# Top-token selection, causal rotary attention and top-2 expert feed-forward layer

A Trainium2 kernel in raw Bass, and a series of changes to it. Each change is traced through the code, then its result is given.

The kernel scores and ranks 750 tokens in each of 4 batches, scatters them in rank order to `sorted_d`, and runs causal rotary attention on the first 525, with PSUM units alternating between two `slots`. A gate then picks two experts per token, and gpsimd scatters the rows into `disp_d`, grouped by expert in 40 tiles of 128 rows. In the tile loop the sync queue loads `x_tile`, the tensor engine transposes and multiplies through `slots` and `o_ps`, and the scalar and vector engines share the copies out of PSUM. The vector engine adds the bias into one of two halves of `y_tile`, the sync queue stores that half to `res_d`, and gpsimd gathers the rows for the final weighted sum. Every handover between queues is ordered by explicit semaphores, mostly counting ones such as `y_out_ready` and `y_out`.

## The inputs

The reference program's inputs, by name, type and shape:

~~~text
x: float32 [4, 750, 192]
L0_tok_gamma: float32 [192]
L0_tok_beta: float32 [192]
L0_tok_w: float32 [192]
L0_tok_b: float32 [1]
L0_attn_Wq: float32 [192, 192]
L0_attn_Wk: float32 [192, 192]
L0_attn_Wv: float32 [192, 192]
L0_attn_Wproj: float32 [192, 192]
L0_ffn_Wg: float32 [192, 8]
L0_ffn_W1: float32 [8, 192, 768]
L0_ffn_b1: float32 [8, 768]
L0_ffn_W2: float32 [8, 768, 192]
L0_ffn_b2: float32 [8, 192]
~~~

## The kernel

This version passes the check below. Parts that the changes do not touch are left out, as marked.

~~~python
from contextlib import ExitStack
import numpy as np
import concourse.bass as bass
from concourse import mybir
F32 = mybir.dt.float32
BF16 = mybir.dt.bfloat16
I32 = mybir.dt.int32
U32 = mybir.dt.uint32
ALU = mybir.AluOpType
ACT = mybir.ActivationFunctionType
AX = mybir.AxisListType
B, N, D = 4, 750, 192
KEEP = int(N * 0.7)
HEADS, HD = 12, 16
E, F = 8, 768
TIN, NIN = 125, 6
TOK, NT = 105, 5
C = D // 2
HALF = HD // 2
P = 128
NTA = B * NT
ROWS = B * KEEP
TILES = (2 * ROWS + E * (P - 1)) // P
LN_EPS = 1e-5
DEN_EPS = 1e-6
S0 = 115
PIECES = [(0, S0, KEEP - S0, 0), (1, 128, KEEP - 128, 410), (0, 0, S0, 807),
          (2, 256, KEEP - 256, 922), (3, 384, KEEP - 384, 1191)]
RUN = 1332
RUN0 = 512 - (KEEP - S0)
TAIL = KEEP - 512
# ... lines 32 to 35 left out
SCORE_SCALE = 1.0 / HD ** 0.5
Q_BLOCKS = [0, 0, 0, 1, 1, 1, 2, 2]
K_BLOCKS = [0, 1, 2, 0, 1, 2, 0, 1]
# ... lines 39 to 71 left out
SLOTTED = ("rank", "xT", "q", "k", "v", "tail", "head", "oT", "yT", "proj", "zT", "logit")
def build_program(nc, x, gamma, beta, w, b_score, wqT, wkT, wvT, wpT, wg, w1, b1, w2, b2,
# ... lines 74 to 84 left out
    with ctx:
        def sb(name, shape, dt=F32):
            return ctx.enter_context(nc.sbuf_tensor(name, shape, dt))
        def dram(name, shape, dt=F32):
            return nc.dram_tensor(name, shape, dt, kind="Internal").ap()
        def sem(name):
            return ctx.enter_context(nc.semaphore(name))
# ... lines 92 to 117 left out
        def stack(par, qk):
            at = par * 12288 + qk * stack_w
            return arena[:, at:at + stack_w].bitcast(BF16)
# ... lines 121 to 143 left out
        def tiny(parts_, *dims, dt=F32):
            n = int(np.prod(dims))
            v = small[0:parts_, used[0]:used[0] + n]
            used[0] += n
            assert used[0] <= 640
            if dt is not F32:
                v = v.bitcast(dt)
            if len(dims) == 2:
                v = v.rearrange("p (a b) -> p a b", a=dims[0])
            return v
# ... lines 154 to 174 left out
        def late(*dims, dt=F32):
            n = int(np.prod(dims))
            v = sq[0:TOK, 0, :][:, rused[0]:rused[0] + n] if rused[0] + n <= RUN else None
            rused[0] += n
            if dt is not F32:
                v = v.bitcast(dt)
            if len(dims) == 2:
                v = v.rearrange("p (a b) -> p a b", a=dims[0])
            return v
# ... lines 184 to 197 left out
        base = r20[:, 496:496 + E]
        tile_cmp = r20[:, 512:512 + TILES * E].rearrange("p (t e) -> p t e", e=E)
        eid_f = r20[:, 832:832 + TILES]
        eid = r20[:, 880:880 + TILES].bitcast(I32)
        posf = late(NTA, E)
        slots = [ctx.enter_context(nc.psum_tensor(f"slot{i}", [P, 1536], F32)) for i in range(2)]
        o_ps = ctx.enter_context(nc.psum_tensor("o_ps", [P, 1024], F32))
        def slot(u):
            return slots[unit_of[u] % 2]
        x_in = [sem(f"x_in{b}") for b in range(B)]
        row_in, w_in, zero_set, zero_out = sem("row_in"), sem("w_in"), sem("zero_set"), sem("zero_out")
        const_set, vec_step = sem("const_set"), sem("vec_step")
        diag_ready, idx_ready = sem("diag_ready"), sem("idx_ready")
        scattered = [sem(f"scattered{b}") for b in range(B)]
        x_loaded, h_loaded = ([sem(f"{n}{b}") for b in range(B)] for n in ("x_loaded", "h_loaded"))
        psum_full, slot_free = sem("psum_full"), [sem("slot_free0"), sem("slot_free1")]
        xT_ready, rope_mul, rotated, hi_ready, rest_ready, mid_ready, parts_ready = (
            sem("xT_ready"), sem("rope_mul"), sem("rotated"), sem("hi_ready"), sem("rest_ready"),
            sem("mid_ready"), sem("parts_ready"))
        parts_out, stack_in = sem("parts_out"), [sem("stack_in0"), sem("stack_in1")]
        v_ready, sq_ready, cub_ready, masked, sig_ready = (
            sem("v_ready"), sem("sq_ready"), sem("cub_ready"), sem("masked"), sem("sig_ready"))
        sq_used = sem("sq_used")
        pool_step = sem("pool_step")
        av_done, o_ready, y_ready, yT_ready, z_ready, zT_ready = (
            sem("av_done"), sem("o_ready"), sem("y_ready"), sem("yT_ready"), sem("z_ready"), sem("zT_ready"))
        w1_in, w2_in, b2_in = sem("w1_in"), sem("w2_in"), sem("b2_in")
        hot_ready, prefix_ready, pos_ready, dispatched = (
            sem("hot_ready"), sem("prefix_ready"), sem("pos_ready"), sem("dispatched"))
        ones_row = sem("ones_row")
        tile_in = [sem(f"tile_in{i}") for i in range(2)]
        tT_full, tT_ready, hid_full, hid_a, hid_b = (
            sem("tT_full"), sem("tT_ready"), sem("hid_full"), sem("hid_a"), sem("hid_b"))
        hT_full, hT_a, hT_b, y_full, y_out_ready = (
            sem("hT_full"), sem("hT_a"), sem("hT_b"), sem("y_full"), sem("y_out_ready"))
        y_out = [sem(f"y_out{i}") for i in range(2)]
        gathered, out_ready, out_done = sem("gathered"), sem("out_ready"), sem("out_done")
        def free_before(u):
            n = unit_of[u]
            return n % 2, n // 2
        def take_slot(eng, u):
            s, k = free_before(u)
            if k:
                eng.wait_ge(slot_free[s], k)
        def full(eng, u):
            eng.wait_ge(psum_full, unit_of[u] + 1)
        block = ctx.enter_context(nc.Block())
        @block.sync
        def _(sp):
# ... lines 247 to 253 left out
            for dst, src in ((wqk_sb[:, 0], wqT), (wqk_sb[:, 1], wkT), (wv_sb, wvT), (wp_sb[:, :, :], wpT),
                             (wg_sb[:, :, :], wg.rearrange("(c p) e -> p c e", c=2)), (cos_sb, rope_cos),
                             (sin_sb, rope_sin), (count_sb[:, :], count.rearrange("(a d) -> a d", a=1).broadcast_to([P, TILES]))):
                sp.dma_start(dst, src).then_inc(w_in, 16)
            sp.wait_ge(zero_set, 1)
            disp_flat = disp_d.rearrange("(p r) d -> p (r d)", p=P)
            for i in range(TILES * D // 1280):
                sp.dma_start(disp_flat[:, 1280 * i:1280 * (i + 1)], zeros).then_inc(zero_out, 16)
            def load_sorted(b):
                sp.wait_ge(scattered[b], 16 * NIN)
                rows = sorted_d[N * b:N * b + KEEP, :].rearrange("(t p) d -> p t d", p=TOK)
                if b:
                    sp.wait_ge(psum_full, unit_of[("xT", b - 1)] + 1)
                sp.dma_start(x_sorted[:, :, :], rows[:, :, D:2 * D]).then_inc(x_loaded[b], 16)
                sp.dma_start(hres[:, NT * b:NT * (b + 1), :], rows[:, :, 0:D]).then_inc(h_loaded[b], 16)
            def stack_parts(m):
                b, qk = m // 2, m % 2
                sp.wait_ge(parts_ready, m + 1)
                sp.dma_start(parts_d[b, qk].rearrange("(a m) s -> m a s", a=6),
                             parts.rearrange("p a b s -> p (a b) s")).then_inc(parts_out, 16)
                sp.wait_ge(parts_out, 16 * (m + 1))
                if b >= 2 and qk == 0:
                    sp.wait_ge(psum_full, unit_of[("head", b - 2, HEADS - 1)] + 1)
                rows = parts_d[b, qk].rearrange("m s -> (m s)").rearrange("(r x) -> r x", r=3 * HD)
                st = stack(b % 2, qk)
                for i, part in enumerate((Q_BLOCKS, K_BLOCKS)[qk]):
                    sp.dma_start(st[HD * i:HD * (i + 1), :], rows[HD * part:HD * (part + 1), :]).then_inc(stack_in[b % 2], 16)
            load_sorted(0)
            stack_parts(0)
# ... lines 283 to 291 left out
            sp.wait_ge(psum_full, unit_of[("head", B - 1, HEADS - 1)] + 1)
            for e in range(E):
                sp.dma_start(w2_sb.rearrange("p (e k d) -> p e k d", e=E, k=6)[:, e],
                             w2[e].rearrange("(k p) d -> p k d", k=6)).then_inc(w2_in, 16)
            sp.wait_ge(av_done, 3 * B)
            sp.dma_start(b2_bc, b2.rearrange("(a e) d -> a (e d)", a=1).broadcast_to([P, E * D])).then_inc(b2_in, 16)
            sp.wait_ge(dispatched, 16 * 2 * NTA)
            def load_tile(par, row):
                sp.dma_start(x_tile[:, par, :], disp_d[bass.ds(row, P), :]).then_inc(tile_in[par], 16)
            for par in range(2):
                sp.sem_inc(y_out[par], 16)
            load_tile(0, 0)
            load_tile(1, P)
            with sp.Fori(0, TILES // 2 - 1) as j:
                for par in range(2):
                    sp.wait_ge(tT_full, 2 * j + par + 1)
                    load_tile(par, (2 * j + par + 2) * P)
                    sp.wait_ge(y_out_ready, 2 * j + par + 2)
                    sp.dma_start(res_d[bass.ds((2 * j + par) * P, P), :], y_tile[:, par, :]).then_inc(y_out[par], 16)
            for par in range(2):
                sp.wait_ge(y_out_ready, TILES + par)
                sp.dma_start(res_d[(TILES - 2 + par) * P:(TILES - 1 + par) * P, :], y_tile[:, par, :]).then_inc(y_out[par], 16)
            for b in range(B):
                sp.wait_ge(out_ready, b + 1)
                sp.dma_start(out[b].rearrange("(t p) d -> p t d", p=TOK), z[:, NT * b:NT * (b + 1), :]).then_inc(out_done, 16)
            sp.wait_ge(out_done, 16 * B)
        @block.gpsimd
        def _(g):
            step = [0]
            def link(ins):
                ins.then_inc(pool_step, 1)
                step[0] += 1
                g.wait_ge(pool_step, step[0])
# ... lines 325 to 333 left out
            link(g.affine_select(out=before[:, :], in_=before[:, :], compare_op=ALU.is_gt, fill=0.0, base=0,
                                 pattern=[[1, TOK]], channel_multiplier=-1))
            g.sem_inc(const_set, 1)
            for b in range(B):
                g.wait_ge(idx_ready, b + 1)
                for t in range(NIN * b, NIN * (b + 1)):
                    g.indirect_dma_start(sorted_d, bass.IndirectOffsetOnAxis(idx[0:TIN, t:t + 1], 0),
                                         xn[:, t, :], None).then_inc(scattered[b], 16)
            def rotate(m):
                g.wait_ge(rope_mul, m + 1)
                if m:
                    g.wait_ge(parts_out, 16 * m)
                g.tensor_tensor(rot[:, 0, :], rot_c[:, 0, :], rot_s[:, 1, :], ALU.subtract)
                g.tensor_tensor(rot[:, 1, :], rot_s[:, 0, :], rot_c[:, 1, :], ALU.add).then_inc(rotated, 1)
            def rest(m):
                g.wait_ge(hi_ready, m + 1)
                g.tensor_tensor(rot, rot, parts[:, 0], ALU.subtract).then_inc(rest_ready, 1)
            def low(m):
                g.wait_ge(mid_ready, m + 1)
                g.wait_ge(rest_ready, m + 1)
                g.tensor_tensor(parts[:, 2], rot, parts[:, 1], ALU.subtract).then_inc(parts_ready, 1)
            def mask(ap, first, groups=None, stride=1):
                pat = ([groups] if groups else []) + [[1, ap.shape[-1]]]
                return g.affine_select(out=ap, in_=ap, compare_op=ALU.is_ge, fill=-1e12, base=first,
                                       pattern=pat, channel_multiplier=-1)
            for u in plan:
# ... lines 360 to 364 left out
                elif u[0] in ("tail", "head"):
                    n = nonlinear_of[u]
                    g.wait_ge(cub_ready, n + 1)
                    c = cub[:, n % 2, :]
                    if u[0] == "tail":
                        mask(c[0:TAIL, 0:HEADS * TAIL].rearrange("p (h s) -> p h s", h=HEADS), 0, [0, HEADS]).then_inc(masked, 1)
                    else:
                        mask(c[:, 807:807 + S0], 0)
                        mask(c[:, 0:P - S0], S0)
                        mask(c[:, 410:410 + P], 0)
                        mask(c[:, 922:922 + P], 0)
                        mask(c[:, 1191:1191 + P], 0).then_inc(masked, 1)
            g.wait_ge(zero_out, 16 * (TILES * D // 1280))
            g.wait_ge(pos_ready, 1)
            for t in range(NTA):
                for pos in (pos1, pos2):
                    g.indirect_dma_start(disp_d, bass.IndirectOffsetOnAxis(pos[:, t:t + 1], 0),
                                         z[:, t, :], None).then_inc(dispatched, 16)
            for par in range(2):
                g.wait_ge(y_out[par], 16 * (TILES // 2 + 1))
            for t in range(NTA):
                for dst, pos in ((y1_g, pos1), (y2_g, pos2)):
                    g.indirect_dma_start(dst[:, t, :], None, res_d,
                                         bass.IndirectOffsetOnAxis(pos[:, t:t + 1], 0)).then_inc(gathered, 16)
        @block.scalar
        def _(act):
            def evacuate_T(u, dst, ready):
                full(act, u)
                s = slot(u)
                act.activation(dst[:, 0, 0:4 * TOK], s[0:C, 0:4 * TOK], ACT.Copy)
                act.activation(dst[:, 1, 0:4 * TOK], s[0:C, 512:512 + 4 * TOK], ACT.Copy)
                act.activation(dst[:, :, 4 * TOK:KEEP], s[0:C, 1024:1024 + 2 * TOK].rearrange("p (c s) -> p c s", c=2),
                               ACT.Copy).then_inc(ready, 1)
                act.wait_ge(ready, count_of[u[0]])
                act.sem_inc(slot_free[free_before(u)[0]], 1)
            count_of = {}
            pending = []
            def sigmoids():
# ... lines 403 to 409 left out
                if u[0] == "tail":
# ... lines 411 to 413 left out
                    dst = [g_tail[:, i].rearrange("p h s -> p (h s)") for i in range(2)]
                else:
                    q = 3 * b + u[2] // 4
                    if q:
# ... lines 418 to 421 left out
                act.activation(dst[1], src, ACT.Sigmoid, scale=2 * K1 * D3 * SCORE_SCALE).then_inc(sig_ready, 1)
            act.wait_ge(zero_out, 16 * (TILES * D // 1280))
            for b in range(B):
                act.wait_ge(scattered[b], 16 * NIN)
            for u in plan:
                kind = u[0]
                count_of[kind] = count_of.get(kind, 0) + 1
                if kind == "xT":
                    if u[1]:
                        full(act, ("v", u[1] - 1))
                    evacuate_T(u, xT, xT_ready)
                elif kind == "zT":
                    evacuate_T(u, yT, zT_ready)
                elif kind == "yT":
                    if u[1]:
                        full(act, ("logit", u[1] - 1))
                    evacuate_T(u, yT, yT_ready)
                elif kind == "q" or kind == "k":
                    m = 2 * u[1] + (kind == "k")
                    act.wait_ge(rotated, m + 1)
                    if m:
                        act.wait_ge(parts_out, 16 * m)
# ... lines 444 to 446 left out
                elif kind == "v":
# ... lines 448 to 460 left out
                    act.wait_ge(v_ready, u[1] + 1)
                    act.sem_inc(slot_free[free_before(u)[0]], 1)
                elif kind in ("tail", "head"):
                    n = nonlinear_of[u]
# ... lines 465 to 468 left out
                    if kind == "tail":
                        act.activation(sq[0:TAIL, n % 2, 0:HEADS * TAIL], s[0:TAIL, 0:HEADS * TAIL], ACT.Square,
                                       scale=SCORE_SCALE).then_inc(sq_ready, 1)
                    else:
                        act.activation(sq[:, n % 2, :], s[:, RUN0:RUN0 + RUN], ACT.Square,
                                       scale=SCORE_SCALE).then_inc(sq_ready, 1)
# ... lines 475 to 487 left out
            def copy_tT(i, par):
                act.wait_ge(tT_full, i + 1)
                act.activation(x_tT[0:C, par], slots[0][0:C, 0:2 * P].rearrange("p (c t) -> p c t", c=2),
                               ACT.Copy).then_inc(tT_ready, 1)
            def relu_a(i, par):
                act.wait_ge(hid_full, i + 1)
                act.activation(hid[:, par, 0:F // 2], slots[par][:, 512:512 + F // 2], ACT.Relu).then_inc(hid_a, 1)
            def copy_hT_a(i, par):
                act.wait_ge(hT_full, i + 1)
                act.activation(hidT[:, par, 0:3], o_ps[:, 0:3 * P].rearrange("p (k t) -> p k t", k=3),
                               ACT.Copy).then_inc(hT_a, 1)
            copy_tT(0, 0)
            copy_tT(1, 1)
            with act.Fori(0, TILES // 2 - 1) as j:
                for par in range(2):
                    relu_a(2 * j + par, par)
                    copy_tT(2 * j + par + 2, par)
                    copy_hT_a(2 * j + par, par)
            for par in range(2):
                relu_a(TILES - 2 + par, par)
                copy_hT_a(TILES - 2 + par, par)
        @block.vector
        def _(dve):
            v = nc.vector
            step = [0]
            def link(ins):
                ins.then_inc(vec_step, 1)
                step[0] += 1
                dve.wait_ge(vec_step, step[0])
            def rsqrt(y, t, a):
                link(v.tensor_scalar(y.bitcast(I32), a.bitcast(I32), -0.5, 1597463007.0, ALU.mult, ALU.add))
                for _ in range(4):
                    link(v.tensor_tensor(t, y, y, ALU.mult))
                    link(v.scalar_tensor_tensor(out=t, in0=t, scalar=-0.5, in1=a, op0=ALU.mult, op1=ALU.mult))
                    link(v.scalar_tensor_tensor(out=y, in0=t, scalar=1.5, in1=y, op0=ALU.add, op1=ALU.mult))
# ... lines 523 to 531 left out
            def score_batch(b):
# ... lines 533 to 537 left out
                s = slice(NIN * b, NIN * (b + 1))
                link(v.tensor_scalar(var_e[0:TIN, s], mv[0:TIN, s, 1], LN_EPS, None, ALU.add))
                rsqrt(rs[0:TIN, s], rs_t[0:TIN, s], var_e[0:TIN, s])
                for t in tiles:
# ... lines 542 to 544 left out
                for t in tiles:
                    last = v.scalar_tensor_tensor(out=junk, in0=xn[:, t, D:2 * D], scalar=1.0, in1=gw,
                                                  op0=ALU.mult, op1=ALU.mult, accum_out=score[0:TIN, t:t + 1])
                    link(last)
                link(v.tensor_scalar(score[0:TIN, s], score[0:TIN, s], konst[0:TIN, 0:1], None, ALU.add))
                if b == 0:
                    dve.wait_ge(const_set, 1)
# ... lines 552 to 555 left out
            def rank_batch(b):
# ... lines 557 to 575 left out
                link(v.tensor_reduce(rs_t[0:TIN, s], cnt[0:TIN, s, :], AX.X, ALU.add))
                v.tensor_scalar(idx[0:TIN, s], rs_t[0:TIN, s], float(N * b), None, ALU.add).then_inc(idx_ready, 1)
            score_batch(0)
            for b in range(B):
# ... lines 580 to 583 left out
            for u in plan:
                kind = u[0]
                if kind == "q" or kind == "k":
# ... lines 587 to 597 left out
                    dve.wait_ge(rope_mul, m + 1)
                    dve.sem_inc(slot_free[free_before(u)[0]], 1)
                elif kind in ("tail", "head"):
                    n = nonlinear_of[u]
                    if kind == "tail":
                        a, c = sq[0:TAIL, n % 2, 0:HEADS * TAIL], cub[0:TAIL, n % 2, 0:HEADS * TAIL]
                        s = slot(u)[0:TAIL, 0:HEADS * TAIL]
                    else:
                        a, c, s = sq[:, n % 2, :], cub[:, n % 2, :], slot(u)[:, RUN0:RUN0 + RUN]
                    dve.wait_ge(sq_ready, n + 1)
# ... lines 608 to 613 left out
                    dve.wait_ge(cub_ready, n + 1)
                    dve.sem_inc(slot_free[free_before(u)[0]], 1)
                elif kind == "oT":
                    q = u[1]
                    full(dve, u)
                    if q % 3 == 0 and q:
                        full(dve, ("yT", q // 3 - 1))
                    o = slot(u)[0:TOK, 0:NT * P].rearrange("p (t h d) -> p t h d", t=NT, h=4)
                    link(v.tensor_scalar(den[0:TOK], o[:, :, :, HD], DEN_EPS, None, ALU.max))
                    link(v.reciprocal(den[0:TOK], den[0:TOK]))
                    g4 = q % 3
                    y4 = y_sb[:, :, 64 * g4:64 * g4 + 64].rearrange("p t (h d) -> p t h d", h=4)
                    for t in range(NT):
                        last = v.tensor_tensor(y4[:, t], o[:, t, :, 0:HD],
                                               den[0:TOK, t].unsqueeze(2).broadcast_to([TOK, 4, HD]), ALU.mult)
                    last.then_inc(y_ready, 1)
                    dve.wait_ge(y_ready, q + 1)
                    dve.sem_inc(slot_free[free_before(u)[0]], 1)
                elif kind == "proj":
                    b = u[1]
                    full(dve, u)
                    dve.wait_ge(h_loaded[b], 16)
                    s = slot(u)
                    for t in range(NT):
                        at = 512 * (t // 2) + D * (t % 2)
                        link(v.tensor_tensor(hres[:, NT * b + t, :], s[0:TOK, at:at + D], hres[:, NT * b + t, :], ALU.add))
                        link(v.bn_stats(stats[0:TOK, :], hres[:, NT * b + t, :]))
                        link(v.bn_aggr(mv2[0:TOK, NT * b + t, :], stats[0:TOK, :]))
                    dve.sem_inc(slot_free[free_before(u)[0]], 1)
                    s5 = slice(NT * b, NT * (b + 1))
                    link(v.tensor_scalar(var_e[0:TOK, 0:NT], mv2[0:TOK, s5, 1], LN_EPS, None, ALU.add))
                    rsqrt(rs[0:TOK, 0:NT], rs_t[0:TOK, 0:NT], var_e[0:TOK, 0:NT])
                    for t in range(NT):
                        tt = NT * b + t
                        last = v.tensor_scalar(z[:, tt, :], hres[:, tt, :], mv2[0:TOK, tt, 0:1], rs[0:TOK, t:t + 1],
                                               ALU.subtract, ALU.mult)
                    last.then_inc(z_ready, 1)
                elif kind == "logit":
                    b = u[1]
                    full(dve, u)
                    link(v.tensor_copy(logits[0:TOK, NT * b:NT * (b + 1), :],
                                       slot(u)[0:TOK, 0:NT * E].rearrange("p (t e) -> p t e", t=NT)))
                    dve.sem_inc(slot_free[free_before(u)[0]], 1)
            def wide8(a):
                return a.unsqueeze(2).broadcast_to([TOK, NTA, E])
# ... lines 659 to 666 left out
            def pick(top, hot):
                link(v.tensor_reduce(top, prob, AX.X, ALU.max))
                link(v.tensor_tensor(cand, prob, wide8(top), ALU.is_equal))
                link(v.scalar_tensor_tensor(out=cand, in0=cand, scalar=-float(E), in1=numbers, op0=ALU.mult, op1=ALU.add))
                link(v.tensor_reduce(ind, cand, AX.X, ALU.min))
                link(v.tensor_scalar(ind, ind, float(E), None, ALU.add))
                link(v.tensor_tensor(hot, numbers, wide8(ind), ALU.is_equal))
            pick(top1, hot1)
# ... lines 675 to 685 left out
            link(v.tensor_tensor_scan(run_tot.rearrange("p e t -> p (e t)"), carry.rearrange("p e t -> p (e t)"),
                                      totals.rearrange("p e t -> p (e t)"), 0.0, ALU.mult, ALU.add))
            link(v.tensor_scalar(n_int, run_tot[:, :, NTA - 1], float(P - 1), None, ALU.add))
            link(v.tensor_scalar(n_int, n_int, 7, None, ALU.arith_shift_right))
            link(v.tensor_copy(n_tiles, n_int))
            link(v.tensor_tensor_scan(ends, ones[0:TOK, 0:E], n_tiles, 0.0, ALU.mult, ALU.add))
# ... lines 692 to 697 left out
            for hot, pos in ((hot1, pos1), (hot2, pos2)):
                link(v.tensor_tensor(cand, posf, hot, ALU.mult))
                link(v.tensor_reduce(ind, cand, AX.X, ALU.add))
                link(v.tensor_copy(pos, ind))
            dve.sem_inc(pos_ready, 1)
            link(v.tensor_tensor(tile_cmp, count_sb[0:TOK, :].unsqueeze(2).broadcast_to([TOK, TILES, E]),
                                 ends.unsqueeze(1).broadcast_to([TOK, TILES, E]), ALU.is_ge))
            link(v.tensor_reduce(eid_f, tile_cmp, AX.X, ALU.add))
            link(v.tensor_scalar(eid_f, eid_f, float(E - 1), None, ALU.min))
            v.tensor_copy(eid, eid_f).then_inc(pos_ready, 1)
            dve.wait_ge(av_done, 3 * B)
            v.memset(x_tT[C:C + 1, :, 1, :], 1.0).then_inc(ones_row, 1)
            dve.wait_ge(b2_in, 16)
            dve.wait_ge(pos_ready, 2)
            dve.sem_inc(y_out_ready, 1)
            with dve.Fori(0, TILES // 2) as j:
                for par in range(2):
                    i = 2 * j + par
                    e = dve.value_load(eid[0:1, bass.ds(i, 1)], min_val=0, max_val=E - 1)
                    dve.wait_ge(hid_full, i + 1)
                    v.tensor_scalar(hid[:, par, F // 2:F], slots[par][:, 1024:1024 + F // 2], 0.0, None, ALU.max).then_inc(hid_b, 1)
                    dve.wait_ge(hT_full, i + 1)
                    v.tensor_copy(hidT[:, par, 3:6], o_ps[:, 512:512 + 3 * P].rearrange("p (k t) -> p k t", k=3)).then_inc(hT_b, 1)
                    dve.wait_ge(y_full, i + 1)
                    dve.wait_ge(y_out[par], 16 * (j + 1))
                    v.tensor_tensor(y_tile[:, par, :], slots[1][:, 0:D], b2_bc[:, bass.ds(e * D, D)], ALU.add).then_inc(y_out_ready, 1)
            dve.wait_ge(gathered, 16 * 2 * NTA)
            for b in range(B):
                for t in range(NT * b, NT * (b + 1)):
                    link(v.scalar_tensor_tensor(out=z[:, t, :], in0=y1_g[:, t, :], scalar=cw1[:, t:t + 1], in1=hres[:, t, :],
                                                op0=ALU.mult, op1=ALU.add))
                    last = v.scalar_tensor_tensor(out=z[:, t, :], in0=y2_g[:, t, :], scalar=cw2[:, t:t + 1], in1=z[:, t, :],
                                                  op0=ALU.mult, op1=ALU.add)
                    if t < NT * (b + 1) - 1:
                        link(last)
                last.then_inc(out_ready, 1)
                dve.wait_ge(out_ready, b + 1)
        @block.tensor
        def _(pe):
            def transposes(u, src, tile0):
                s = slot(u)
                for t in range(NT):
                    for c in range(2):
                        dst = s[0:C, 512 * c + TOK * t:512 * c + TOK * (t + 1)] if t < 4 else \
                            s[0:C, 1024 + TOK * c:1024 + TOK * (c + 1)]
                        last = pe.transpose(dst, src[:, tile0 + t, C * c:C * (c + 1)], ident[0:TOK, 0:TOK])
                last.then_inc(psum_full, 1)
            pe.wait_ge(const_set, 1)
            for u in plan:
                kind = u[0]
                if kind in SLOTTED:
                    take_slot(pe, u)
                    s = slot(u)
                if kind == "rank":
                    pe.wait_ge(diag_ready, u[1] + 1)
                    pe.matmul(s[0:TIN, 0:4 * TIN], ones[0:TIN, 0:TIN], sdiag[:, 0:4, :], start=True, stop=True)
                    flat = sdiag.rearrange("p t j -> p (t j)")
                    pe.matmul(s[0:TIN, 500:512], ones[0:TIN, 0:TIN], flat[:, 500:512], start=True, stop=True)
                    pe.matmul(s[0:TIN, 512:N], ones[0:TIN, 0:TIN], flat[:, 512:N], start=True, stop=True).then_inc(psum_full, 1)
                elif kind == "xT":
                    pe.wait_ge(x_loaded[u[1]], 16)
                    transposes(u, x_sorted, 0)
                elif kind in ("q", "k"):
                    pe.wait_ge(xT_ready, u[1] + 1)
                    pe.wait_ge(w_in, 16 * 8)
                    for two in range(2):
                        for lo, hi, at in ((0, 350, 512 * two), (350, KEEP, 1024 + 175 * two)):
                            for c in range(2):
                                last = pe.matmul(s[0:C, at:at + hi - lo], wqk_sb[:, int(kind == "k"), c, two, :],
                                                 xT[:, c, lo:hi], start=(c == 0), stop=(c == 1))
                    last.then_inc(psum_full, 1)
                elif kind == "v":
                    for t in range(NT):
                        n = min(P, KEEP - P * t)
                        at = 512 * (t // 2) + D * (t % 2)
                        for c in range(2):
                            last = pe.matmul(s[0:n, at:at + D], xT[:, c, P * t:P * t + n], wv_sb[:, c, :],
                                             start=(c == 0), stop=(c == 1))
                    last.then_inc(psum_full, 1)
                elif kind in ("tail", "head"):
# ... lines 778 to 781 left out
                    if kind == "tail":
                        for h in range(HEADS):
                            last = pe.matmul(s[0:TAIL, TAIL * h:TAIL * (h + 1)], ks[:, h, 512:KEEP], qs[:, h, 512:KEEP],
                                             start=True, stop=True)
                    else:
                        h = u[2]
                        for kt, q0, n, at in PIECES:
# ... lines 789 to 825 left out
                elif kind == "proj":
                    pe.wait_ge(yT_ready, u[1] + 1)
                    for t in range(NT):
                        at = 512 * (t // 2) + D * (t % 2)
                        for c in range(2):
                            last = pe.matmul(s[0:TOK, at:at + D], yT[:, c, TOK * t:TOK * (t + 1)], wp_sb[:, c, :],
                                             start=(c == 0), stop=(c == 1))
                    last.then_inc(psum_full, 1)
                elif kind == "zT":
                    pe.wait_ge(z_ready, u[1] + 1)
                    transposes(u, z, NT * u[1])
                elif kind == "logit":
                    pe.wait_ge(zT_ready, u[1] + 1)
                    for t in range(NT):
                        for c in range(2):
                            last = pe.matmul(s[0:TOK, E * t:E * (t + 1)], yT[:, c, TOK * t:TOK * (t + 1)], wg_sb[:, c, :],
                                             start=(c == 0), stop=(c == 1))
                    last.then_inc(psum_full, 1)
# ... lines 844 to 854 left out
            def transpose_in(par, i, j):
                pe.wait_ge(tile_in[par], 16 * (j + 1))
                pe.wait_ge(tT_ready, i)
                pe.transpose(slots[0][0:C, 0:P], x_tile[:, par, 0:C], ident[:, :])
                pe.transpose(slots[0][0:C, P:2 * P], x_tile[:, par, C:D], ident[:, :]).then_inc(tT_full, 1)
            def multiply_w1(par, i):
                e = pe.value_load(eid[0:1, bass.ds(i, 1)], min_val=0, max_val=E - 1)
                pe.wait_ge(tT_ready, i + 1)
                for half in range(2):
                    dst = slots[par][:, 512 * (half + 1):512 * (half + 1) + F // 2]
                    for c, k in ((0, C), (1, C + 1)):
                        last = pe.matmul(dst, x_tT[0:k, par, c, :],
                                         w1_sb[0:k, bass.ds(e * (2 * F) + (c * F + half * (F // 2)), F // 2)],
                                         start=(c == 0), stop=(c == 1))
                last.then_inc(hid_full, 1)
            def stage_out(par, i):
                e = pe.value_load(eid[0:1, bass.ds(i, 1)], min_val=0, max_val=E - 1)
                pe.wait_ge(hid_a, i + 1)
                pe.wait_ge(hid_b, i + 1)
                for k in range(6):
                    last = pe.transpose(o_ps[:, 512 * (k // 3) + P * (k % 3):512 * (k // 3) + P * (k % 3 + 1)],
                                        hid[:, par, P * k:P * (k + 1)], ident[:, :])
                last.then_inc(hT_full, 1)
                pe.wait_ge(hT_a, i + 1)
                pe.wait_ge(hT_b, i + 1)
                pe.wait_ge(y_out_ready, i + 1)
                for k in range(6):
                    last = pe.matmul(slots[1][:, 0:D], hidT[:, par, k, :], w2_sb[:, bass.ds(e * (6 * D) + k * D, D)],
                                     start=(k == 0), stop=(k == 5))
                last.then_inc(y_full, 1)
            transpose_in(0, 0, 0)
            multiply_w1(0, 0)
            transpose_in(1, 1, 0)
            with pe.Fori(0, TILES // 2 - 1) as j:
                multiply_w1(1, 2 * j + 1)
                transpose_in(0, 2 * j + 2, j + 1)
# ... lines 891 to 893 left out
                stage_out(1, 2 * j + 1)
            multiply_w1(1, TILES - 1)
            stage_out(0, TILES - 2)
            stage_out(1, TILES - 1)
def kernel(x, L0_tok_gamma, L0_tok_beta, L0_tok_w, L0_tok_b, L0_attn_Wq, L0_attn_Wk, L0_attn_Wv, L0_attn_Wproj,
           L0_ffn_Wg, L0_ffn_W1, L0_ffn_b1, L0_ffn_W2, L0_ffn_b2):
    import concourse.bacc as bacc
    from concourse.bass_utils import run_bass_kernel_spmd
    def chunks(w):
        return np.ascontiguousarray(np.asarray(w).reshape(D, 2, C).transpose(2, 1, 0))
    def rotary_chunks(w):
        return np.ascontiguousarray(np.asarray(w).reshape(HEADS, HALF, 2, 2, C).transpose(4, 3, 2, 1, 0)).reshape(C, 2, 2, C)
    freq = (np.float32(1.0) / np.float32(10000.0) ** (np.arange(HALF, dtype=np.float32) / np.float32(HALF))).astype(np.float32)
    angle = (np.repeat(freq, HEADS)[:, None] * np.arange(KEEP, dtype=np.float32)[None, :]).astype(np.float32)
    arrays = {
        "x": x, "gamma": L0_tok_gamma, "beta": L0_tok_beta, "w": L0_tok_w, "b_score": L0_tok_b,
        "wqT": rotary_chunks(L0_attn_Wq), "wkT": rotary_chunks(L0_attn_Wk),
        "wvT": chunks(L0_attn_Wv), "wpT": chunks(L0_attn_Wproj),
        "wg": L0_ffn_Wg, "w1": L0_ffn_W1, "b1": L0_ffn_b1, "w2": L0_ffn_W2, "b2": L0_ffn_b2,
        "rope_cos": np.cos(angle), "rope_sin": np.sin(angle), "count": np.arange(TILES, dtype=np.float32),
    }
    nc = bacc.Bacc("TRN2", target_bir_lowering=False, num_devices=1)
    arrays = {k: np.ascontiguousarray(a) for k, a in arrays.items()}
    args = [nc.dram_tensor(k, a.shape, mybir.dt.from_np(a.dtype), kind="ExternalInput").ap() for k, a in arrays.items()]
    out = nc.dram_tensor("out", (B, KEEP, D), F32, kind="ExternalOutput").ap()
# ... lines 919 to 922 left out
~~~

## The check

Each version is built for the chip and then run in the instruction-level simulator with its race detector on. The run must end, and the outputs must be finite and agree with the reference within bounds. A version can fail by a data race (a PSUM bank conflict among them), a semaphore race, a deadlock, NaN or inf, wrong values, a read of memory that it has not written, or a refusal by the build. The simulator fills memory that was never written with NaN and refuses most reads of bytes that still belong to an earlier tile.

## Change 1, to the kernel above

~~~diff
--- before.py
+++ after.py
@@ -298,18 +298,16 @@
             sp.wait_ge(dispatched, 16 * 2 * NTA)
             def load_tile(par, row):
                 sp.dma_start(x_tile[:, par, :], disp_d[bass.ds(row, P), :]).then_inc(tile_in[par], 16)
-            for par in range(2):
-                sp.sem_inc(y_out[par], 16)
             load_tile(0, 0)
             load_tile(1, P)
             with sp.Fori(0, TILES // 2 - 1) as j:
                 for par in range(2):
                     sp.wait_ge(tT_full, 2 * j + par + 1)
                     load_tile(par, (2 * j + par + 2) * P)
-                    sp.wait_ge(y_out_ready, 2 * j + par + 2)
+                    sp.wait_ge(y_out_ready, 2 * j + par + 1)
                     sp.dma_start(res_d[bass.ds((2 * j + par) * P, P), :], y_tile[:, par, :]).then_inc(y_out[par], 16)
             for par in range(2):
-                sp.wait_ge(y_out_ready, TILES + par)
+                sp.wait_ge(y_out_ready, TILES - 1 + par)
                 sp.dma_start(res_d[(TILES - 2 + par) * P:(TILES - 1 + par) * P, :], y_tile[:, par, :]).then_inc(y_out[par], 16)
             for b in range(B):
                 sp.wait_ge(out_ready, b + 1)
@@ -381,7 +379,7 @@
                     g.indirect_dma_start(disp_d, bass.IndirectOffsetOnAxis(pos[:, t:t + 1], 0),
                                          z[:, t, :], None).then_inc(dispatched, 16)
             for par in range(2):
-                g.wait_ge(y_out[par], 16 * (TILES // 2 + 1))
+                g.wait_ge(y_out[par], 16 * (TILES // 2))
             for t in range(NTA):
                 for dst, pos in ((y1_g, pos1), (y2_g, pos2)):
                     g.indirect_dma_start(dst[:, t, :], None, res_d,
@@ -709,17 +707,18 @@
             v.memset(x_tT[C:C + 1, :, 1, :], 1.0).then_inc(ones_row, 1)
             dve.wait_ge(b2_in, 16)
             dve.wait_ge(pos_ready, 2)
-            dve.sem_inc(y_out_ready, 1)
             with dve.Fori(0, TILES // 2) as j:
                 for par in range(2):
                     i = 2 * j + par
                     e = dve.value_load(eid[0:1, bass.ds(i, 1)], min_val=0, max_val=E - 1)
                     dve.wait_ge(hid_full, i + 1)
+                    dve.wait_ge(hT_full, i)
                     v.tensor_scalar(hid[:, par, F // 2:F], slots[par][:, 1024:1024 + F // 2], 0.0, None, ALU.max).then_inc(hid_b, 1)
                     dve.wait_ge(hT_full, i + 1)
+                    dve.wait_ge(y_full, i)
                     v.tensor_copy(hidT[:, par, 3:6], o_ps[:, 512:512 + 3 * P].rearrange("p (k t) -> p k t", k=3)).then_inc(hT_b, 1)
                     dve.wait_ge(y_full, i + 1)
-                    dve.wait_ge(y_out[par], 16 * (j + 1))
+                    dve.wait_ge(y_out[par], 16 * j)
                     v.tensor_tensor(y_tile[:, par, :], slots[1][:, 0:D], b2_bc[:, bass.ds(e * D, D)], ALU.add).then_inc(y_out_ready, 1)
             dve.wait_ge(gathered, 16 * 2 * NTA)
             for b in range(B):
@@ -871,13 +870,15 @@
                 e = pe.value_load(eid[0:1, bass.ds(i, 1)], min_val=0, max_val=E - 1)
                 pe.wait_ge(hid_a, i + 1)
                 pe.wait_ge(hid_b, i + 1)
+                pe.wait_ge(hT_a, i)
+                pe.wait_ge(hT_b, i)
                 for k in range(6):
                     last = pe.transpose(o_ps[:, 512 * (k // 3) + P * (k % 3):512 * (k // 3) + P * (k % 3 + 1)],
                                         hid[:, par, P * k:P * (k + 1)], ident[:, :])
                 last.then_inc(hT_full, 1)
                 pe.wait_ge(hT_a, i + 1)
                 pe.wait_ge(hT_b, i + 1)
-                pe.wait_ge(y_out_ready, i + 1)
+                pe.wait_ge(y_out_ready, i)
                 for k in range(6):
                     last = pe.matmul(slots[1][:, 0:D], hidT[:, par, k, :], w2_sb[:, bass.ds(e * (6 * D) + k * D, D)],
                                      start=(k == 0), stop=(k == 5))
~~~

The change removes the initial increments of `y_out` and `y_out_ready`, lowers the waits that counted them, and adds waits on `hT_full`, `y_full`, `hT_a` and `hT_b`. Two things are to be checked: whether every store to `res_d` starts only after its tile is written to `y_tile`, and whether `stage_out` overwrites `slots[1][:, 0:D]` only after the vector engine has read the previous tile.

`y_out_ready` is now raised only by the add into `y_tile`, once per tile, so tile i's add brings it to i + 1. The sync loop waits for `2 * j + par + 1`, which is i + 1, and the two stores after the loop wait for 39 and 40, for tiles 38 and 39. Each store therefore follows its own add. In the other direction, the add of trip j waits for `16 * j`, the j earlier stores from that half. Each half is stored 19 times in the loop and once after it, and gpsimd waits for all 20.

`stage_out` writes `slots[1][:, 0:D]` after `pe.wait_ge(y_out_ready, i)`. Count i means that the adds of tiles 0 to i - 1 have completed, and each add reads exactly that region. For tile 0 there is no earlier sum to protect. The added `hT_full`, `y_full`, `hT_a` and `hT_b` waits ask for i, the count that the preceding tile's own waits already required, so none of them can block.

Verdict: it passes the check.

Result: the version passed the check.

## Change 2, on top of change 1

~~~diff
--- before.py
+++ after.py
@@ -209,7 +209,7 @@
         const_set, vec_step = sem("const_set"), sem("vec_step")
         diag_ready, idx_ready = sem("diag_ready"), sem("idx_ready")
         scattered = [sem(f"scattered{b}") for b in range(B)]
-        x_loaded, h_loaded = ([sem(f"{n}{b}") for b in range(B)] for n in ("x_loaded", "h_loaded"))
+        x_loaded, h_loaded = [sem(f"x_loaded{i}") for i in range(2)], sem("h_loaded")
         psum_full, slot_free = sem("psum_full"), [sem("slot_free0"), sem("slot_free1")]
         xT_ready, rope_mul, rotated, hi_ready, rest_ready, mid_ready, parts_ready = (
             sem("xT_ready"), sem("rope_mul"), sem("rotated"), sem("hi_ready"), sem("rest_ready"),
@@ -264,8 +264,8 @@
                 rows = sorted_d[N * b:N * b + KEEP, :].rearrange("(t p) d -> p t d", p=TOK)
                 if b:
                     sp.wait_ge(psum_full, unit_of[("xT", b - 1)] + 1)
-                sp.dma_start(x_sorted[:, :, :], rows[:, :, D:2 * D]).then_inc(x_loaded[b], 16)
-                sp.dma_start(hres[:, NT * b:NT * (b + 1), :], rows[:, :, 0:D]).then_inc(h_loaded[b], 16)
+                sp.dma_start(x_sorted[:, :, :], rows[:, :, D:2 * D]).then_inc(x_loaded[b % 2], 16)
+                sp.dma_start(hres[:, NT * b:NT * (b + 1), :], rows[:, :, 0:D]).then_inc(h_loaded, 16)
             def stack_parts(m):
                 b, qk = m // 2, m % 2
                 sp.wait_ge(parts_ready, m + 1)
@@ -499,6 +499,7 @@
             with act.Fori(0, TILES // 2 - 1) as j:
                 for par in range(2):
                     relu_a(2 * j + par, par)
+                    act.wait_ge(hid_full, 2 * j + par + 1)
                     copy_tT(2 * j + par + 2, par)
                     copy_hT_a(2 * j + par, par)
             for par in range(2):
@@ -630,7 +631,7 @@
                 elif kind == "proj":
                     b = u[1]
                     full(dve, u)
-                    dve.wait_ge(h_loaded[b], 16)
+                    dve.wait_ge(h_loaded, 16 * (b + 1))
                     s = slot(u)
                     for t in range(NT):
                         at = 512 * (t // 2) + D * (t % 2)
@@ -754,7 +755,7 @@
                     pe.matmul(s[0:TIN, 500:512], ones[0:TIN, 0:TIN], flat[:, 500:512], start=True, stop=True)
                     pe.matmul(s[0:TIN, 512:N], ones[0:TIN, 0:TIN], flat[:, 512:N], start=True, stop=True).then_inc(psum_full, 1)
                 elif kind == "xT":
-                    pe.wait_ge(x_loaded[u[1]], 16)
+                    pe.wait_ge(x_loaded[u[1] % 2], 16 * (u[1] // 2 + 1))
                     transposes(u, x_sorted, 0)
                 elif kind in ("q", "k"):
                     pe.wait_ge(xT_ready, u[1] + 1)
~~~

The change replaces per-batch load semaphores with two alternating `x_loaded` semaphores and one `h_loaded`, with cumulative thresholds, and adds a scalar-engine wait on `hid_full`. Two things are to be checked: whether `h_loaded` at `16 * (b + 1)` guarantees that batch `b` has landed in `hres`, and whether `x_loaded[b % 2]` at its threshold guarantees that batch `b` has landed in `x_sorted`.

All four `hres` loads now raise one `h_loaded`, and the vector engine waits for `16 * (b + 1)`. A load spans 105 partitions, and the Trainium skill's page on DMA bandwidth and descriptors picks the largest divisor up to 16: 15 engines post one each, and the sequencer writes the remaining one at once. A later load adds its own early step to the same count. No printed wait asks for `h_loaded` before batch 1's or batch 2's load; the `psum_full` wait in `load_sorted` guards `x_sorted` alone. The threshold 16 at `proj` therefore names no particular load, which is a semaphore race.

`x_loaded[0]` serves batches 0 and 2. Batch 2's load waits for batch 1's transposes, these need batch 1's load, and that load waits for batch 0's transposes, which passed `x_loaded[0]` at 16. Loads sharing a semaphore never overlap there. The `hid_full` wait repeats `relu_a`'s count.

Verdict: it fails with a semaphore race.

Result: the version failed with a semaphore race.

~~~text
SemaphoreRace: DVE (I-2802) waits for semaphore $118 h_loaded >= 16, which can be met by SP (I-77) (incremented it to 16) and also by SP (I-129) (incremented it to 48): on hardware the wait may pass after either.
~~~

## Change 3, on top of change 1

~~~diff
--- before.py
+++ after.py
@@ -499,6 +499,7 @@
             with act.Fori(0, TILES // 2 - 1) as j:
                 for par in range(2):
                     relu_a(2 * j + par, par)
+                    act.wait_ge(hid_full, 2 * j + par + 1)
                     copy_tT(2 * j + par + 2, par)
                     copy_hT_a(2 * j + par, par)
             for par in range(2):
@@ -870,8 +871,6 @@
                 e = pe.value_load(eid[0:1, bass.ds(i, 1)], min_val=0, max_val=E - 1)
                 pe.wait_ge(hid_a, i + 1)
                 pe.wait_ge(hid_b, i + 1)
-                pe.wait_ge(hT_a, i)
-                pe.wait_ge(hT_b, i)
                 for k in range(6):
                     last = pe.transpose(o_ps[:, 512 * (k // 3) + P * (k % 3):512 * (k // 3) + P * (k % 3 + 1)],
                                         hid[:, par, P * k:P * (k + 1)], ident[:, :])
~~~

The change removes the waits on `hT_a` and `hT_b` at count `i` before the transposes in `stage_out`, and adds a scalar-engine wait on `hid_full` before `copy_tT`. Two things are to be checked: whether both engines have read the previous tile from `o_ps` before those transposes overwrite it, and whether the added `hid_full` count is always reached without needing the `copy_tT` behind it.

The transposes of tile i write `o_ps`; the scalar engine reads columns 0 to 383 and raises `hT_a`, and the vector engine reads columns 512 to 895 and raises `hT_b`. Before those transposes `pe.wait_ge(hid_b, i + 1)` remains. The vector instruction that raises `hid_b` to i + 1 stands behind the preceding tile's `dve.wait_ge(y_full, i + 1)`, which in that pass asks for i. `y_full` reaches i only through the matmuls of tile i - 1 in `stage_out`, which run after the retained waits for `hT_a` and `hT_b` at i. Both reads are thus complete before `o_ps` is overwritten. For tile 0 the removed waits asked for 0.

The added `act.wait_ge(hid_full, 2 * j + par + 1)` follows `relu_a(2 * j + par, par)`, which has just waited for that count. `multiply_w1` posts it after `tT_ready` at 2 * j + par + 1, raised by the `copy_tT` of that same tile. That copy was issued before the loop or in an earlier trip, so the wait needs nothing behind it.

Verdict: it passes the check.

Result: the version passed the check.
